# A change to a kernel

A Trainium2 kernel in raw Bass. Each change is traced through the code before it is run; then its result is given, and at the end why.

## The inputs

From the reference program:

~~~python
kernel_name = 'mk_decoder_postln_d1_seqx_r4_98a34b'
~~~

The reference program's inputs, by name, type and shape:

~~~text
x: float32 [4, 512, 256]
ctx_1024: float32 [4, 512, 256]
L0_attn_w_in: float32 [128, 256]
L0_attn_w_out: float32 [256, 128]
L0_attn_w_gate: float32 [256, 256]
L0_attn_b_gate: float32 [256]
L0_attn_log_decay: float32 [64]
L0_attn_frequency: float32 [64]
L0_attn_coupling: float32 [4, 16, 16]
L0_attn_w_mlp1: float32 [1024, 256]
L0_attn_b_mlp1: float32 [1024]
L0_attn_w_mlp2: float32 [256, 1024]
L0_attn_b_mlp2: float32 [256]
L0_attn_ln1_g: float32 [256]
L0_attn_ln1_b: float32 [256]
L0_attn_ln2_g: float32 [256]
L0_attn_ln2_b: float32 [256]
L0_xattn_wq_w: float32 [256, 256]
L0_xattn_wq_b: float32 [256]
L0_xattn_wk_w: float32 [256, 256]
L0_xattn_wk_b: float32 [256]
L0_xattn_wv_w: float32 [256, 256]
L0_xattn_wv_b: float32 [256]
L0_xattn_wo_w: float32 [256, 256]
L0_xattn_wo_b: float32 [256]
L0_ffn_Wr: float32 [48, 256]
L0_ffn_W1: float32 [48, 4, 256, 256]
L0_ffn_b1: float32 [48, 4, 256]
L0_ffn_W2: float32 [48, 4, 256, 64]
L0_ffn_b2: float32 [48, 4, 64]
~~~

## The kernel

This version passes the check below. Parts that the changes do not touch are left out, as marked.

~~~python
from contextlib import ExitStack
import numpy as np
import concourse.bass as bass
from concourse import mybir
F32 = mybir.dt.float32
BF16 = mybir.dt.bfloat16
U32 = mybir.dt.uint32
I32 = mybir.dt.int32
ALU = mybir.AluOpType
ACT = mybir.ActivationFunctionType
AX = mybir.AxisListType
P = 128
B, T, D = 4, 512, 256
# ... lines 14 to 24 left out
NPC = 3
NPR = 6
SK = NPR * HD
SX = SK + GH * NPC
# ... lines 29 to 32 left out
E, S = 48, 4
# ... lines 34 to 36 left out
NP = E // 2
RING = 6
# ... lines 39 to 84 left out
    def now(self, b, k):
        return (b * self.per + (self.per + k)) * self.unit
    def before(self, b, k):
        return (b * self.per + k) * self.unit
def build(nc, x, ctx_in, w_in, w_gate, w_out, coupling, w_mlp1, w_mlp2, w_q, w_kv, w_o, w_r,
# ... lines 90 to 92 left out
    b2_rows = nc.dram_tensor("b2_rows", (NP, NPC, 2, D), BF16, kind="Internal").ap()
    pieces = nc.dram_tensor("pieces", (2, NPC, KT, P, T), BF16, kind="Internal").ap()
    stack = ExitStack()
    with stack:
# ... lines 97 to 102 left out
        PS = stack.enter_context(nc.psum_tensor("PS", [P, 8 * 512], F32))
        def bank(n, k=1):
            return PS[:, n * 512:(n + k) * 512]
        X = sb("X", [P, B * TT, D])
# ... lines 107 to 127 left out
        nst = sb("nst", [P, 2, TT, GH, NPC], BF16)
# ... lines 129 to 160 left out
        ph_m = carve(C)
        mag = carve(1)
        xn1 = carve(TT * D).rearrange("p (t n) -> p t n", t=TT)
        used[0] = 0
        KTs = carve(NH * T // 2).bitcast(BF16).rearrange("p (h n) -> p h n", h=NH)
        QTs = carve(NH * T // 2).bitcast(BF16).rearrange("p (h n) -> p h n", h=NH)
        pbs = carve(2 * GH * T)
        pb = [pbs[:, n * GH * T:(n + 1) * GH * T].rearrange("p (h n) -> p h n", h=GH)
              for n in range(2)]
        oTs = carve(T)
        assert used[0] >= mlp_end
        aT = carve(KT * T).rearrange("p (k n) -> p k n", k=KT)
        Vb = carve(TT * NH * VW).rearrange("p (t h v) -> p t h v", t=TT, h=NH)
        prepared = used[0]
        kp = carve(NPC * KT * T // 2).bitcast(BF16).rearrange("p (c k n) -> p c k n", c=NPC, k=KT)
        kr = carve(KT * T).rearrange("p (k n) -> p k n", k=KT)
        cTs = [carve(KT * T).rearrange("p (k n) -> p k n", k=KT) for _ in range(2)]
        over = ring_a[:, 0, :]
        qp = over[:, 0:NPC * KT * T // 2].bitcast(BF16)\
            .rearrange("p (c k n) -> p c k n", c=NPC, k=KT)
        qr = over[:, NPC * KT * T // 2:NPC * KT * T // 2 + KT * T]\
            .rearrange("p (k n) -> p k n", k=KT)
        x2b = over[:, W1C:W1C + TT * D].rearrange("p (t n) -> p t n", t=TT)
        yr = Y[:, :, :].rearrange("p a d -> p (a d)")
        otok = yr[:, 1024:2048].rearrange("p (t n) -> p t n", t=TT)
        oT2 = yr[:, 2048:3072].rearrange("p (k n) -> p k n", k=KT)
        xs = yr[:, 3072:4096].rearrange("p (t n) -> p t n", t=TT)
        x2T = aT
        assert NPC * KT * T // 2 + KT * T <= W1C
        used[0] = 0
        slot = [ring_a[:, n, :] for n in range(3)] + [A[:, prepared:prepared + W1C + W2C]]
        slot += [carve(W1C + W2C) for _ in range(3)]
        assert used[0] <= prepared <= ARENA - W1C - W2C
        w1_of = [w[:, 0:W1C].rearrange("p (e k n) -> p e k n", e=2, k=KT) for w in slot]
        w2_of = [w[:, W1C:].rearrange("p (e s m k) -> p e s m k", e=2, s=S, m=M2 // P)
                 for w in slot]
        apart_sums = [slot[n][:, 0:B * TT * D].rearrange("p (a d) -> p a d", d=D)
                      for n in (RING - 1, 0)]
        x_flat = X[:, :, :].rearrange("p a d -> p (a d)")
        LG2 = yr[:, 0:1024]
        top_v = yr[:, 1024:1088]
        top_i = yr[:, 1088:1152].bitcast(U32)
        top_f = yr[:, 1152:1216]
        pick = yr[:, 1216:1280]
        sel_v = yr[:, 1280:1344]
        sel_i = yr[:, 1344:1408]
        far_v = yr[:, 1408:1472]
        near_v = yr[:, 1536:1600]
        far_i = yr[:, 1472:1536]
        smx = yr[:, 1792:1800]
        wcol = yr[:, 1800:1824]
        icol = yr[:, 1824:1848].bitcast(U32)
        jcol = yr[:, 1848:1872].bitcast(U32)
        icf = yr[:, 1872:1896]
        jcf = yr[:, 1896:1920]
        off = yr[:, 1920:1921]
        b1_s = yr[:, 2048:2432].rearrange("p (e c a) -> p e c a", e=NP, a=2)
        pair_of = yr[0:2 * NPC, 2432:2496].bitcast(BF16)
        HB = x_flat[:, 0:1024]
        hb = x_flat[:, 1024:2048]
        b2_s = [x_flat[0:2 * NPC, 2048 + n * D:2048 + n * D + D // 2].bitcast(BF16)
                for n in range(RING)]
        b2_f = over[0:E, W1C:W1C + D]
        b2_p = over[0:E, W1C + D:W1C + D + NPC * D // 2].bitcast(BF16)\
            .rearrange("p (c n) -> p c n", c=NPC)
        flat = [m[:, :, :].rearrange("p k n -> p (k n)") for m in (wkv_s, wq_s, wo_s)] + [row]
        free = [(m, a) for m in flat for a in range(0, m.shape[1], D)]
        def reuse():
            m, a = free.pop(0)
            return m[:, a:a + D]
        xg = [reuse() for _ in range(RING)]
        xgT = x_flat[:, 3584:3840].rearrange("p (k n) -> p k n", k=KT)
        ye = [reuse() for _ in range(RING)]
        small = reuse()
        sidx = [small[:, RING + n:RING + n + 1].bitcast(U32) for n in range(RING)]
        fstats = small[:, 128:128 + B * TT * 6].rearrange("p (a n) -> p a n", n=6)
        fmv = small[:, 32:32 + B * TT * 2].rearrange("p (a n) -> p a n", n=2)
        fve = small[:, 64:64 + B * TT]
        frstd = small[:, 80:80 + B * TT]
        fshift = small[:, 96:96 + B * TT]
        w_vec = sem("w_vec")
        w_in_s = sem("w_in_s")
        w_mix = sem("w_mix")
        w_gate_s = sem("w_gate_s")
        rows_in = sem("rows_in")
        w_mlp = sem("w_mlp")
        w_att = sem("w_att")
        consts = sem("consts")
        setup = sem("setup")
        trig = sem("trig")
        wc_mm = sem("wc_mm")
        x_in = signal("x_in", 1, 16)
        ln1 = signal("ln1", 2 * TT + TT)
        rs1 = signal("rs1", 2)
        xt1 = signal("xt1", 1)
        xe1 = signal("xe1", 2)
        beta = signal("beta", 2)
        rots = signal("rots", 5)
        gpre = signal("gpre", 1)
        gact = signal("gact", 1)
        yrot = signal("yrot", 2)
        hmm = signal("hmm", 1)
        hgs = signal("hgs", 1)
        res = signal("res", 3)
        ln2 = signal("ln2", 3 * TT)
        rs2 = signal("rs2", 2)
        xt2 = signal("xt2", 1)
        xe2 = signal("xe2", 2)
        m1 = signal("m1", MT)
        silu = signal("silu", MT)
        m2 = signal("m2", 1)
        ln3 = signal("ln3", 1 + 3 * TT)
        rs3 = signal("rs3", 2)
        c_in = [signal(f"c_in{n}", 1, 16) for n in range(2)]
        xs_in = signal("xs_in", 1, 16)
        xob = signal("xob", 1)
        xtp = signal("xtp", KT)
        xte = signal("xte", KT)
        kpr = signal("kpr", KT)
        qpr = signal("qpr", KT)
        ksa = signal("ksa", KT + 1)
        ksd = signal("ksd", KT + 1)
# ... lines 283 to 298 left out
        msk = signal("msk", NG * TT)
        pvs = signal("pvs", NG * TT)
        oev = signal("oev", NG)
        otp = signal("otp", NG)
        odv = signal("odv", NG * 2)
        o2t = signal("o2t", KT)
        o2e = signal("o2e", KT)
        omm = signal("omm", 2)
        ln4 = signal("ln4", 2 + 3 * TT)
        rs4 = signal("rs4", 2)
        x2t = signal("x2t", KT)
        x2e = signal("x2e", KT)
        lgm = signal("lgm", 1)
        lge = signal("lge", 1)
        x2o = signal("x2o", 2, 16)
        zsum = sem("zsum")
        b1_in = sem("b1_in")
        topk = sem("topk")
        wexp = sem("wexp")
        far_in = sem("far_in")
        icm = sem("icm")
        w1_ring = [signal(f"w1_ring{n}", 1, 16) for n in range(RING + 1)]
        w2_ring = [signal(f"w2_ring{n}", 1, 16) for n in range(RING + 1)]
        b_ring = [signal(f"b_ring{n}", 1, 16) for n in range(RING)]
        six = signal("six", 1)
        gathered = [sem(f"gathered{n}") for n in range(RING)]
        scattered = [sem(f"scattered{n}") for n in range(2)]
        apart_in = [sem(f"apart_in{n}") for n in range(B)]
        joined = sem("joined")
        xgt = signal("xgt", 1)
        xge = signal("xge", 1)
        h1m = signal("h1m", 2)
        hea = signal("hea", 1)
        hed = signal("hed", 1)
        htm = signal("htm", 2)
        hbs = signal("hbs", 2)
        gel = signal("gel", 2)
        y2m = signal("y2m", 1)
        yws = signal("yws", 2)
        fin_in = [sem(f"fin_in{n}") for n in range(B)]
        fsum = sem("fsum")
        fjoin = sem("fjoin")
        flast = sem("flast")
        fnorm = sem("fnorm")
        fstat = sem("fstat")
        fvar = sem("fvar")
        froot = sem("froot")
        fout = sem("fout")
        stored = sem("stored")
        vset = sem("vset")
        pool_held = sem("pool_held")
        dve_held = sem("dve_held")
        offs = sem("offs")
        b2_in = sem("b2_in")
        b2_split = sem("b2_split")
        b2_out = sem("b2_out")
        VALUES, CHOSEN, SHIFTED, ROWS, WEIGHED, TOPK = 22, 31, 33, 34, 39, 40
        CONSTS, SETUP = 11, 19
        def final_sum(b):
            return bank(b - 1, 2).rearrange("p (t d) -> p t d", d=D)
        def logit_rows(b):
            return slice(64, P) if isinstance(b, int) and b >= 2 else slice(0, 64)
        def chain(p):
            return (p % 2, p // 2) if p < APART else (0, p - APART // 2)
        x_v = x.rearrange("b (t p) d -> b p t d", p=P)
        ctx_v = ctx_in.rearrange("b (k p) t -> b p k t", p=P)
        pieces_v = [pieces[n].rearrange("c k p t -> p c k t") for n in range(2)]
        out_v = out.rearrange("b (t p) d -> p (b t) d", p=P)
        x2_v = x2_rows.rearrange("(p b t) d -> b p t d", p=P, b=B)
        sums_v = sums.rearrange("(a p b t) d -> a b p t d", p=P, b=B, a=4)
        sums_all = sums.rearrange("(a p n) d -> a p n d", p=P, a=4)
        def wide(ap, n):
            return ap.unsqueeze(1).to_broadcast([ap.shape[0], n, ap.shape[1]])
        spare_banks = [5, 7]
        score_banks, exp_banks = (0, 1, 2), (3, 4)
        def spare(k):
            return bank(spare_banks[k % 2])
        def slots(b, do, first=False, last=False):
            for g in range(NG):
                prev = (b, g - 1) if g > 0 else None if first else (b - 1, NG - 1)
                then = (b, g + 1) if g + 1 < NG else None if last else (b + 1, 0)
                for j in range(TT):
                    steps = [], [], [], []
                    for n, names in enumerate(TASKS.get((g, j), ())):
                        steps[n].extend((name, b + ahead, k) for name, k, ahead in names
                                        if not (first and ahead < 0 or last and ahead > 0))
                    do(b, g, j, prev, then, *steps)
        early = [(name, 0, k) for name in ("query_in", "key") for k in range(KT)]
        middle = [("split_k", 0, 0), ("query", 0, 0), ("query", 0, 1), ("split_q", 0, 0)]
        late = [(name, 0, k) for *_, name, k, ahead in IN_TIME if name == "value" and ahead > 0]
        finish = [(name, B - 1, k) for *_, name, k, ahead in IN_TIME if ahead < 0]
        block = stack.enter_context(nc.Block())
        @block.sync
        def _(sp):
            sp.sem_inc(x_in.s, 16)
            sp.dma_start(X[:, 0:TT, :], x_v[0]).then_inc(x_in.s, 16)
            sp.dma_start(wi_s, w_in.rearrange("(k p) n -> p k n", p=P)).then_inc(w_in_s, 16)
            sp.dma_start(wg_s, w_gate.rearrange("(k p) n -> p k n", p=P)).then_inc(w_gate_s, 16)
            sp.wait_ge(x_in.s, x_in.now(0, 1))
            sp.dma_start(X[:, TT:2 * TT, :], x_v[1]).then_inc(x_in.s, 16)
            sp.dma_start(wm1_s, w_mlp1.rearrange("(k p) n -> p k n", p=P)).then_inc(w_mlp, 16)
            sp.dma_start(wm2_s, w_mlp2.rearrange("(k p) n -> p k n", p=P)).then_inc(w_mlp, 16)
            with sp.Fori(2, B) as b:
                sp.wait_ge(x_in.s, x_in.before(b, 1))
                sp.dma_start(X[:, bass.ts(b, TT), :], x_v[b]).then_inc(x_in.s, 16)
            sp.dma_start(row[:, R_M2:RCOLS], rows[:, R_M2:].to_broadcast([P, RCOLS - R_M2]))\
                .then_inc(rows_in, 16)
            sp.dma_start(wkv_s[:], w_kv.rearrange("(k p) n -> p k n", p=P)).then_inc(w_att, 16)
            sp.dma_start(wq_s[:], w_q.rearrange("(k p) n -> p k n", p=P)).then_inc(w_att, 16)
            sp.dma_start(wo_s[:], w_o.rearrange("(k p) n -> p k n", p=P)).then_inc(w_att, 16)
            sp.dma_start(wr_s[:], w_r.rearrange("(k p) n -> p k n", p=P)).then_inc(w_att, 16)
            sp.wait_ge(x_in.s, x_in.now(B - 1, 1))
            sp.wait_ge(rows_in, 16)
            sp.wait_ge(w_mlp, 32)
            sp.wait_ge(w_att, 64)
            def weights(u, p, first=True, second=True):
                if first:
                    sp.dma_start(slot[u][:, 0:W1C], experts[p][:, 0:W1C])\
                        .then_inc(w1_ring[u].s, 16)
                if second:
# ... lines 419 to 438 left out
            def tokens_in(b):
                sp.wait_ge(xtp.s, xtp.before(b, KT))
                sp.dma_start(xs, X[:, bass.ts(b, TT), :]).then_inc(xs_in.s, 16)
# ... lines 442 to 471 left out
            sp.wait_ge(b2_split, 2 * NPC - 1)
            for c in range(NPC):
                sp.dma_start(b2_rows[:, c], b2_p[:, c, :]).then_inc(b2_out, 16)
            key_out(0)
            context_in(1)
            tokens_in(1)
            sp.wait_ge(b2_out, 16 * NPC)
            sp.wait_ge(m1.s, m1.now(B - 1, MT))
            keys_in(0, 0)
            query_out(0)
            queries_in(0, 0)
            keys_in(0, 1)
            queries_in(0, 1)
            sp.wait_ge(m2.s, m2.now(B - 1, 1))
            for g in (2, 3):
                keys_in(0, g)
                queries_in(0, g)
            for b in range(B - 1):
                for g in kq_in:
                    sp.wait_ge(g.s, g.now(b, NRD))
                query_out(b + 1)
                key_out(b + 1)
                if b + 2 < B:
                    tokens_in(b + 2)
                    context_in(b + 2)
                for g in (0, 1):
                    keys_in(b + 1, g)
                    queries_in(b + 1, g)
                if b > 0:
                    outputs(b - 1)
                for g in (2, 3):
                    keys_in(b + 1, g)
                    queries_in(b + 1, g)
            weights(0, 0, second=False)
            sp.wait_ge(vpr.s, vpr.now(B - 1, 2))
            weights(3, 3)
            outputs(B - 2)
            outputs(B - 1)
            for g in w1_ring + w2_ring + b_ring:
                sp.sem_inc(g.s, 16)
            sp.wait_ge(lge.s, lge.now(B - 1, 1))
            sp.dma_start(b1_s, b1).then_inc(b1_in, 16)
            sp.wait_ge(x2o.s, x2o.now(B - 1, 2))
            sp.wait_ge(x2t.s, x2t.now(B - 1, KT))
            for u in range(RING):
                if u not in (1, 2, 3):
                    weights(u, u, first=(u > 0))
                sp.dma_start(b2_s[u], b2_rows[u].rearrange("c e d -> (c e) d")).then_inc(b_ring[u].s, 16)
            weights(RING, NP - 1)
            def refill(r, ring):
                for u in ring:
                    sp.wait_ge(h1m.s, h1m.now((r - 1) * RING + u, 2))
                    weights(u, r * RING + u, second=False)
                    sp.wait_ge(y2m.s, y2m.now((r - 1) * RING + u, 1))
                    weights(u, r * RING + u, first=False)
                    sp.dma_start(b2_s[u], b2_rows[r * RING + u].rearrange("c e d -> (c e) d")).then_inc(b_ring[u].s, 16)
            with sp.Fori(1, NP // RING - 1) as r:
                refill(r, range(RING))
            refill(NP // RING - 1, range(RING - 1))
            sp.wait_ge(y2m.s, y2m.now(NP - RING - 1, 1))
            sp.dma_start(b2_s[RING - 1],
                         b2_rows[NP - 1].rearrange("c e d -> (c e) d")).then_inc(b_ring[RING - 1].s, 16)
            sp.wait_ge(scattered[1], 16 * APART // 2)
            for b in range(B):
                tiles = slice(b * TT, (b + 1) * TT)
                sp.wait_ge(y2m.s, y2m.now(NP - RING + b, 1))
                sp.dma_start(apart_sums[0][:, tiles, :], sums_v[2, b]).then_inc(apart_in[b], 16)
                sp.wait_ge(h1m.s, h1m.now(NP - RING + b + 2, 2))
                sp.dma_start(apart_sums[1][:, tiles, :], sums_v[3, b]).then_inc(apart_in[b], 16)
            sp.wait_ge(scattered[0], 16 * (NP - APART // 2))
            for b in range(B):
                sp.dma_start(X[:, b * TT:(b + 1) * TT, :], sums_v[0, b]).then_inc(fin_in[b], 16)
                sp.dma_start(Y[:, b * TT:(b + 1) * TT, :], sums_v[1, b]).then_inc(fin_in[b], 16)
            for n, b in enumerate(FINAL[:-1]):
                sp.wait_ge(fout, (n + 1) * TT)
                sp.dma_start(out_v[:, b * TT:(b + 1) * TT, :], X[:, b * TT:(b + 1) * TT, :])\
                    .then_inc(stored, 16)
            sp.wait_ge(fnorm, 2)
            sp.dma_start(out_v[:, B * TT - 2:B * TT, :], X[:, B * TT - 2:B * TT, :])\
                .then_inc(stored, 16)
            sp.wait_ge(stored, 16 * (B + 1))
        @block.gpsimd
        def _(pool):
            for g in (rs1, yrot, res, rs2, rs3):
                pool.sem_inc(g.s, g.per)
            step = [0]
            def const(ins):
                step[0] += 1
                ins.then_inc(consts, 1)
            def settle():
                pool.wait_ge(consts, step[0])
            const(pool.memset(ident[:], 0.0))
            const(pool.memset(identb[:], 0.0))
            const(pool.memset(causal[:], 0.0))
            const(pool.memset(mhalf[:], -0.5))
            const(pool.memset(zrow[:], 0.0))
            const(pool.memset(decay, 1.0))
            const(pool.iota(ph_i, pattern=[[1, C]], base=0, channel_multiplier=0))
            settle()
            for m in (ident, identb):
                const(pool.affine_select(out=m[:], in_=m[:], compare_op=ALU.not_equal, fill=1.0,
                                         base=0, pattern=[[-1, P]], channel_multiplier=1))
            const(pool.affine_select(out=causal[:], in_=causal[:],
                                     compare_op=ALU.is_ge, fill=NEG, base=0,
                                     pattern=[[-1, P]], channel_multiplier=1))
            settle()
            const(pool.memset(decay.rearrange("p (n c) -> p n c", c=C)[:, :, C - 1:C], 0.0))
            def root(norm, rs, b, k):
                pool.wait_ge(norm.s, norm.now(b, k))
                pool.sem_inc(pool_held, 1)
                pool.tensor_scalar(ve[:], mv[:, :, 1], EPS, None, ALU.add).then_inc(rs.s, 1)
                pool.wait_ge(rs.s, rs.now(b, 1))
                pool.tensor_tensor(rstd[:], ve[:], mhalf[:], ALU.pow).then_inc(rs.s, 1)
            def rotated(b, beside=False):
                pool.wait_ge(rots.s, rots.now(b, 5))
                pool.wait_ge(hmm.s, hmm.before(b, 1))
                y3 = ysc.rearrange("p (n c) -> p n c", c=C)
                pool.tensor_tensor(yc.rearrange("p (n c) -> p n c", c=C), y3,
                                   wide(cos_t[:], NCH), ALU.mult).then_inc(yrot.s, 1)
                if beside:
                    return
                pool.tensor_tensor(ys.rearrange("p (n c) -> p n c", c=C), y3,
                                   wide(sin_t[:], NCH), ALU.mult).then_inc(yrot.s, 1)
            def ahead(b):
                xb, yb = X[:, bass.ts(b, TT), :], Y[:, bass.ts(b, TT), :]
                pool.wait_ge(ln2.s, ln2.now(b, 3 * TT))
                pool.sem_inc(pool_held, 1)
                pool.tensor_tensor(xb, xb, yb, ALU.add).then_inc(res.s, 1)
                pool.wait_ge(res.s, res.now(b, 2))
# ... lines 601 to 618 left out
            for c in range(NPC):
                pool.tensor_copy(b2_p[:, c, :], b2_f).then_inc(b2_split, 1)
                pool.wait_ge(b2_split, 2 * c + 1)
                if c + 1 < NPC:
# ... lines 623 to 643 left out
            def with_bias(b):
                xb = X[:, bass.ts(b, TT), :]
# ... lines 646 to 671 left out
            pool.memset(pair_of, 0.0).then_inc(offs, 1)
            for c in range(NPC):
                pool.wait_ge(offs, 3 + c)
                pool.affine_select(out=pair_of, in_=pair_of, compare_op=ALU.not_equal, fill=1.0,
# ... lines 676 to 683 left out
            def gather(p, u, again=False):
# ... lines 685 to 687 left out
                pool.indirect_dma_start(
                    xg[u], None, x2_rows,
                    bass.IndirectOffsetOnAxis(ap=icol[:, p:p + 1], axis=0))\
                    .then_inc(gathered[u], 16)
            def rows_of(p, u):
                pool.tensor_copy(sidx[u % RING], jcol[:, bass.ds(p, 1)]).then_inc(six.s, 1)
            def scatter(p, u):
# ... lines 695 to 699 left out
                pool.wait_ge(yws.s, p + 3)
                pool.sem_inc(pool_held, 1)
                pool.indirect_dma_start(
                    sums, bass.IndirectOffsetOnAxis(ap=sidx[u], axis=0), ye[u], None,
# ... lines 704 to 708 left out
            for p in range(NP):
                scatter(p, p % RING)
                if p + RING < NP:
                    gather(p + RING, p % RING, again=True)
                if p + 1 < NP:
# ... lines 714 to 736 left out
        def _(dve):
# ... lines 738 to 791 left out
            link(dve.tensor_copy(wc_s, bank(0).rearrange("p (k n) -> p k n", k=2)))
            assert step[0] == SETUP, step
            def rotate(b):
                ps0 = bank(2).rearrange("p (n c) -> p n c", c=C)
                ps1 = bank(3).rearrange("p (n c) -> p n c", c=C)
# ... lines 797 to 811 left out
            def gate_in(b):
# ... lines 813 to 815 left out
                dve.tensor_tensor(gz, bank(6, 2).rearrange("p (t n) -> p t n", t=TT),
                                  wide(row[:, R_GATE:R_GATE + D], TT), ALU.add)\
                    .then_inc(gpre.s, 1)
            def gate_out(b):
                dve.wait_ge(gact.s, gact.now(b, 1))
                dve.wait_ge(hmm.s, hmm.now(b, 1))
                dve.tensor_tensor(hg, bank(2, 2).rearrange("p (t n) -> p t n", t=TT), gz,
                                  ALU.mult).then_inc(hgs.s, 1)
            def residual(b):
                dve.wait_ge(hgs.s, hgs.now(b, 1))
                dve.tensor_tensor(Y[:, bass.ts(b, TT), :], X[:, bass.ts(b, TT), :], hg,
# ... lines 827 to 831 left out
            def ln_out(b):
                dve.wait_ge(res.s, res.now(b, 3))
                dve.wait_ge(m2.s, m2.now(b, 1))
                xb = X[:, bass.ts(b, TT), :]
                dve.tensor_tensor(xb, bank(6, 2).rearrange("p (t n) -> p t n", t=TT), xb,
# ... lines 837 to 899 left out
            def maxima(group, banks):
                for i, u, heads in banks:
# ... lines 902 to 907 left out
                    dve.tensor_reduce(Mx[:, g % 2, i, heads[0]:heads[-1] + 1],
                                      bank(score_banks[(g * NSH + u) % 3])[:, 0:len(heads) * w]
# ... lines 910 to 936 left out
            def dve_output(b, m):
# ... lines 938 to 941 left out
                dve.tensor_tensor(x2b[:, 2 * m:2 * m + 2, :],
                                  spare(m).rearrange("p (t n) -> p t n", t=2),
                                  X[:, bass.ds(b * TT + 2 * m, 2), :], ALU.add).then_inc(ln4.s, 1)
# ... lines 945 to 987 left out
            for m in range(2):
# ... lines 989 to 994 left out
                dve.tensor_tensor(x2b[:, pair, :], bank(m).rearrange("p (t n) -> p t n", t=2),
# ... lines 996 to 1006 left out
            for g in (hed, hbs, yws):
# ... lines 1008 to 1013 left out
            dve.wait_ge(lge.s, lge.now(B - 1, 1))
            for r in range(CAP // 8):
                v = top_v[:, 8 * r:8 * r + 8]
                then(dve.max(v, LG2))
                then(dve.max_index(top_i[:, 8 * r:8 * r + 8], v, LG2))
                if r + 1 < CAP // 8:
                    then(dve.match_replace(LG2, v, LG2, NEG))
            lo = slice(0, 64)
            tile_of = far_v
            then(dve.tensor_scalar(tile_of, top_i, float(1 / P), 0.5 / P - 0.5, ALU.mult, ALU.add))
            then(dve.tensor_scalar(tile_of, tile_of, ROUND, ROUND, ALU.add, ALU.subtract))
            then(dve.scalar_tensor_tensor(top_f, tile_of, 1.0 / (B * TT) - P, top_i, ALU.mult,
                                          ALU.add))
            then(dve.tensor_scalar(far_i[lo, :], top_f[64:P, ::-1], 0.5, None, ALU.add))
            then(dve.tensor_tensor(sel_i[lo, :], top_f[lo, :], far_i[lo, :], ALU.subtract))
            dve.wait_ge(far_in, 1)
            then(dve.tensor_tensor(pick[lo, :], top_v[lo, :], near_v[lo, :], ALU.is_ge))
            then(dve.tensor_tensor(sel_i[lo, :], sel_i[lo, :], pick[lo, :], ALU.mult))
            then(dve.tensor_tensor(sel_i[lo, :], sel_i[lo, :], far_i[lo, :], ALU.add))
            assert steps[0] == CHOSEN, steps
            then(dve.tensor_tensor(sel_v[lo, :], top_v[lo, :], near_v[lo, :], ALU.max))
            then(dve.tensor_scalar(smx[lo, 1:2], top_v[lo, 0:1], near_v[lo, CAP - 1:CAP], -1.0,
                                   ALU.max, ALU.mult))
            assert steps[0] == SHIFTED, steps
            rows_at = bank(0)[:, 32:32 + NP]
            dve.wait_ge(icm, 1)
            then(dve.tensor_scalar(icol, rows_at, float(B * TT), None, ALU.mult))
            assert steps[0] == ROWS, steps
            dve.wait_ge(offs, 4)
            then(dve.tensor_scalar(jcf, rows_at, float(B * TT), off, ALU.mult, ALU.add))
            apart = jcf.rearrange("p (n a) -> p n a", a=2)[:, 0:APART // 2, 1]
            then(dve.tensor_scalar(apart, apart, float(2 * B * T), None, ALU.add))
            then(dve.tensor_copy(jcol, jcf))
            dve.wait_ge(wexp, 1)
            then(dve.reciprocal(smx[lo, 3:4], smx[lo, 2:3]))
            then(dve.tensor_scalar(sel_v[lo, :], sel_v[lo, :], smx[lo, 3:4], None, ALU.mult))
            assert steps[0] == WEIGHED, steps
            dve.wait_ge(icm, 2)
            then(dve.tensor_copy(wcol, bank(0)[:, 0:NP]))
            assert steps[0] == TOPK, steps
            dve.wait_ge(b1_in, 16)
            def second_half(p):
                dve.wait_ge(h1m.s, h1m.now(p, 2))
                dve.wait_ge(htm.s, htm.before(p, 2))
                dve.tensor_copy(HB[:, 512:1024], bank(2)).then_inc(hed.s, 1)
            def hidden_bias(p):
                for a in range(2):
                    dve.wait_ge(htm.s, htm.now(p, a + 1))
                    if a == 0:
                        dve.wait_ge(y2m.s, y2m.before(p, 1))
                    dve.tensor_tensor(
                        hb[:, a * 512:(a + 1) * 512].rearrange("p (c n) -> p c n", c=8),
                        bank(3 + a).rearrange("p (c n) -> p c n", c=8),
                        b1_s[:, bass.ds(p, 1), 4 * a:4 * a + 4, :]
                        .rearrange("p e c a -> p (e c a)").unsqueeze(2).to_broadcast([P, 8, CAP]),
                        ALU.add).then_inc(hbs.s, 1)
            def weigh(p, u, free):
                dve.wait_ge(y2m.s, y2m.now(p, 1))
                if free is not None:
                    dve.wait_ge(*free)
                dve.tensor_scalar(ye[u % RING], bank(5 + u % 2)[:, 0:D], wcol[:, bass.ds(p, 1)],
                                  None, ALU.mult).then_inc(yws.s, 1)
            def join(b):
                dve.wait_ge(apart_in[b], 32)
                part = [m[:, b * TT:(b + 1) * TT, :] for m in apart_sums]
                dve.tensor_tensor(part[0], part[0], part[1], ALU.add).then_inc(joined, 1)
            second_half(0)
            hidden_bias(0)
            for u in range(RING):
                second_half(u + 1)
                hidden_bias(u + 1)
                weigh(u, u, None)
            with dve.Fori(1, NP // RING - 1) as r:
                for u in range(RING):
                    p = r * RING + u
                    second_half(p + 1)
                    weigh(p, u, (scattered[u % 2], 16 * (3 * r + u // 2 - 2)))
                    hidden_bias(p + 1)
            for u in range(RING):
                p = NP - RING + u
                home, ahead = chain(p - RING)
                if p + 1 < NP:
                    second_half(p + 1)
                weigh(p, u, (scattered[home], 16 * (ahead + 1)))
                if p + 1 < NP:
                    hidden_bias(p + 1)
                if u >= RING - B:
                    join(u - RING + B)
            for n, b in enumerate(FINAL):
                tiles = slice(b * TT, (b + 1) * TT)
                if n < 2:
                    xb = X[:, tiles, :]
                    dve.wait_ge(fin_in[b], 32)
                    dve.tensor_tensor(xb, xb, Y[:, tiles, :], ALU.add).then_inc(fsum, 1)
                    dve.wait_ge(joined, B)
                    dve.wait_ge(fsum, 2 * n + 1)
                    dve.tensor_tensor(xb, xb, apart_sums[0][:, tiles, :], ALU.add)\
                        .then_inc(fsum, 1)
                    dve.wait_ge(fsum, 2 * n + 2)
                    xb = [X[:, t, :] for t in range(b * TT, (b + 1) * TT)]
                else:
                    dve.wait_ge(fjoin, n - 1)
                    xb = [final_sum(b)[:, t, :] for t in range(TT)]
                for t in range(TT):
                    dve.bn_stats(fstats[:, b * TT + t, :], xb[t]).then_inc(fstat, 1)
                for t in range(TT):
                    dve.wait_ge(fstat, n * TT + t + 1)
                    dve.bn_aggr(fmv[:, b * TT + t, :], fstats[:, b * TT + t, :]).then_inc(fvar, 1)
            last = slice((B - 1) * TT, B * TT)
            dve.wait_ge(fvar, B * TT)
            dve.tensor_scalar(fve[:, last], fmv[:, last, 1], EPS, None, ALU.add).then_inc(flast, 1)
            dve.tensor_scalar(fshift[:, last], fmv[:, last, 0], -1.0, None, ALU.mult)\
                .then_inc(flast, 1)
            dve.wait_ge(froot, 4 * (B - 1) + 1)
            for t in range(B * TT - 2, B * TT):
                dve.tensor_scalar(X[:, t, :], final_sum(B - 1)[:, t % TT, :], fmv[:, t, 0:1],
                                  frstd[:, t:t + 1], ALU.subtract, ALU.mult).then_inc(fnorm, 1)
        @block.scalar
        def _(act):
            for g in (xe1, gact, xe2, silu):
                act.sem_inc(g.s, g.per)
# ... lines 1135 to 1141 left out
            def turned(xT, xt, xe, used, g, be, b, at):
                act.wait_ge(xt.s, xt.now(b, 1))
                act.wait_ge(*used)
                for k in range(KT):
                    act.activation(xT[:, k, :], bank(at + k), ACT.Identity,
# ... lines 1147 to 1155 left out
            def hidden(b, tiles):
                for m in tiles:
                    act.wait_ge(m1.s, m1.now(b, m + 1))
                    act.wait_ge(m2.s, m2.before(b, 1))
                    act.activation(hid[:, m, :], bank(HIDDEN[m % 4]), ACT.Silu,
# ... lines 1161 to 1199 left out
            def act_logits(b, k):
                act.wait_ge(lgm.s, lgm.now(b, 1))
                at = b % 2 if isinstance(b, int) else b
                act.activation(LG2[logit_rows(b), bass.ts(at, T)], spare(0)[logit_rows(b), :],
# ... lines 1204 to 1210 left out
            def exponentials(b, g, j):
                w = T - j * P
                t = g * TT + j
                for n, heads in enumerate(SHARED[j], FIRST[j]):
# ... lines 1215 to 1218 left out
                    act.activation(
                        pb[j % 2][:, heads[0]:heads[-1] + 1, 0:w],
                        bank(exp_banks[(g * NSH + n) % 2])[:, 0:len(heads) * w]
# ... lines 1222 to 1224 left out
            def group_out(b, g):
                act.wait_ge(otp.s, otp.now(b, g) if g > 0 else otp.before(b, NG))
                act.wait_ge(pvs.s, pvs.now(b, TT * (g + 1)))
                act.activation(oTs, bank(6), ACT.Copy).then_inc(oev.s, 1)
# ... lines 1229 to 1269 left out
            def tokens(p):
                act.wait_ge(xgt.s, xgt.now(p, 1))
                act.wait_ge(h1m.s, h1m.before(p, 2))
                act.activation(xgT.rearrange("p k n -> p (k n)"), bank(0)[:, 0:KT * P], ACT.Copy)\
                    .then_inc(xge.s, 1)
            def first_half(p):
                act.wait_ge(h1m.s, h1m.now(p, 1))
                act.wait_ge(htm.s, htm.before(p, 1))
                act.activation(HB[:, 0:512], bank(1), ACT.Copy).then_inc(hea.s, 1)
# ... lines 1279 to 1287 left out
            with act.Fori(0, NP // RING - 1) as r:
# ... lines 1289 to 1293 left out
            for u in range(RING):
                p = NP - RING + u
                if p + 1 < NP:
                    first_half(p + 1)
                if p + 2 < NP:
                    tokens(p + 2)
                if p + 1 < NP:
# ... lines 1301 to 1315 left out
        def _(pe):
            for g in (xt1, beta, hmm, xt2, m1, m2):
                pe.sem_inc(g.s, g.per)
            def run_idle(n, at):
                for _ in range(n):
                    pe.matmul(bank(at), identb[:], wide(ident[:].bitcast(BF16), 2), start=True,
                              stop=True, skip_group_check=True)
            def turn(ln, xt, src, b, at, read):
                pe.wait_ge(*read)
                for t in range(TT):
                    pe.wait_ge(ln.s, ln.now(b, 2 * TT + t + 1))
                    for j in range(KT):
                        mm = pe.transpose(bank(at + j)[:, t * P:(t + 1) * P],
# ... lines 1329 to 1334 left out
            def project(b, free=None):
                pe.wait_ge(xe1.s, xe1.now(b, KT))
                pe.wait_ge(hgs.s, hgs.before(b, 1))
                for v in range(2):
                    for k in range(KT):
                        mm = pe.matmul(bank(2 + v), wi_s[:, k, v * P:(v + 1) * P], xT1[:, k, :],
# ... lines 1341 to 1358 left out
            def expand(b, tiles):
                pe.wait_ge(xe2.s, xe2.now(b, KT))
                for m in tiles:
                    pe.wait_ge(silu.s, silu.before(b, MT + m - 3) if m < 4 else silu.now(b, m - 3))
                    for k in range(KT):
                        mm = pe.matmul(bank(HIDDEN[m % 4]), wm1_s[:, k, m * P:(m + 1) * P],
# ... lines 1365 to 1454 left out
            def scores(group, banks):
                for i, u, heads in banks:
# ... lines 1457 to 1464 left out
                    o = bank(score_banks[(g * NSH + u) % 3])
                    pe.matmul(o[:, 0:len(heads) * w].rearrange("p (h n) -> p h n", h=len(heads))
                              [:, :, i * P:w], identb[:], wide(causal[:], len(heads)),
                              start=True, stop=False, skip_group_check=True)
                    for a, h in enumerate(heads):
                        mm = pe.matmul(o[:, a * w:(a + 1) * w],
                                       QTs[0:SK, g * GH + h, i * P:(i + 1) * P],
                                       KTs[0:SK, g * GH + h, 0:w], start=False, stop=True,
                                       skip_group_check=True)
# ... lines 1474 to 1481 left out
            def shifted(b, g, j):
                w = T - j * P
                for n, heads in enumerate(SHARED[j], FIRST[j]):
# ... lines 1485 to 1490 left out
                    for a, h in enumerate(heads):
                        mm = pe.matmul(bank(exp_banks[(g * NSH + n) % 2])[:, a * w:(a + 1) * w],
# ... lines 1493 to 1496 left out
            def values(b, g, j):
# ... lines 1498 to 1502 left out
                for h in range(GH):
                    mm = pe.matmul(bank(6)[VW * h:VW * (h + 1), j * P:T], Vb[:, j, g * GH + h, :],
# ... lines 1505 to 1536 left out
            def output_half(k):
# ... lines 1538 to 1540 left out
                for m in range(2):
                    for t in range(2):
                        mm = pe.matmul(bank(m)[:, t * D:(t + 1) * D],
                                       oT2[:, k, (2 * m + t) * P:(2 * m + t + 1) * P],
                                       wo_s[:, k, :], start=(k == 0 and t == 0), stop=(k == 1),
                                       skip_group_check=True)
# ... lines 1547 to 1603 left out
            run_idle(24, 2)
            o = [take(k, x2e, x2e.now(B - 1, KT)) for k in range(KT)]
            for t in range(TT):
                pe.wait_ge(ln4.s, ln4.now(B - 1, 2 + 2 * TT + t + 1))
                for k in range(KT):
                    mm = pe.transpose(o[k][:, t * P:(t + 1) * P], x2b[:, t, k * P:(k + 1) * P],
                                      ident[:])
                    if t == TT - 1:
                        mm.then_inc(x2t.s, 1)
            run_idle(3, 2)
            pe_logits(B - 1, 0)
            for g in (xgt, h1m, htm, y2m):
                pe.sem_inc(g.s, g.per)
            pe.wait_ge(topk, VALUES)
            run_idle(7, 7)
            pe.wait_ge(topk, CHOSEN)
            for a in range(2):
                half = slice(32 * a, 32 * a + 32)
                mm = pe.matmul(bank(0)[CAP * a:CAP * a + CAP, 32:64], sel_i[half, :],
                               ident[half, half], start=True, stop=True)
            mm.then_inc(icm, 1)
            run_idle(2, 7)
            pe.wait_ge(topk, WEIGHED)
            for a in range(2):
                half = slice(32 * a, 32 * a + 32)
                mm = pe.matmul(bank(0)[CAP * a:CAP * a + CAP, 0:32], sel_v[half, :],
                               ident[half, half], start=True, stop=True)
            mm.then_inc(icm, 1)
            run_idle(6, 7)
            pe.wait_ge(topk, TOPK)
            pe.wait_ge(lge.s, lge.now(B - 1, 1))
            def tokens(p, u, r):
                pe.wait_ge(gathered[u], 16 * (r + 1))
                pe.wait_ge(xge.s, xge.before(p, 1))
                for k in range(KT):
                    mm = pe.transpose(bank(0)[:, k * P:(k + 1) * P],
                                      xg[u][:, k * P:(k + 1) * P], ident[:])
                mm.then_inc(xgt.s, 1)
            def first(p, u, r):
                pe.wait_ge(xge.s, xge.now(p, 1))
                pe.wait_ge(w1_ring[u].s, w1_ring[u].now(r, 1))
                for n in range(2):
                    pe.wait_ge((hea, hed)[n].s, (hea, hed)[n].before(p, 1))
                    for k in range(KT):
                        for e in range(2):
                            mm = pe.matmul(bank(1 + n)[CAP * e:CAP * (e + 1), :],
                                           xgT[:, k, CAP * e:CAP * (e + 1)],
                                           w1_of[u][:, e, k, n * 512:(n + 1) * 512],
                                           start=(k == 0), stop=(k == KT - 1))
                    mm.then_inc(h1m.s, 1)
            def across(p):
                for a in range(2):
                    pe.wait_ge((hea, hed)[a].s, (hea, hed)[a].now(p, 1))
                    pe.wait_ge(hbs.s, hbs.before(p, a + 1))
                    for c in range(4):
                        n = 4 * a + c
                        mm = pe.transpose(bank(3 + a)[:, c * P:(c + 1) * P],
                                          HB[:, n * P:(n + 1) * P], ident[:])
                    mm.then_inc(htm.s, 1)
            def second(p, u, r, weights=None):
                pe.wait_ge(b_ring[u].s, b_ring[u].now(r, 1))
                y = bank(5 + u % 2)
                v, filling = weights or (u, r)
                pe.wait_ge(w2_ring[v].s, w2_ring[v].now(filling, 1))
                pe.wait_ge(gel.s, gel.now(p, 2))
                pe.wait_ge(yws.s, p + 1)
                pe.matmul(y[:, 0:D], pair_of, b2_s[u], start=True, stop=False,
                          skip_group_check=True)
                for sl in range(S):
                    for m in range(M2 // P):
                        c = sl * (M2 // P) + m
                        for e in range(2):
                            mm = pe.matmul(y[CAP * e:CAP * (e + 1), sl * KO:(sl + 1) * KO],
                                           hb[:, c * P + CAP * e:c * P + CAP * (e + 1)],
                                           w2_of[v][:, e, sl, m, :], start=False,
                                           stop=(m == M2 // P - 1), skip_group_check=True)
                mm.then_inc(y2m.s, 1)
            def join_part(b, n, part):
                rows_of = slice(b * TT + 2 * n, b * TT + 2 * n + 2)
                return pe.matmul(bank(b - 1 + n), ident[:],
                                 part[:, rows_of, :].rearrange("p t d -> p (t d)"),
                                 start=(part is not X and part is not Y), stop=(part is Y),
                                 skip_group_check=True)
            pe.wait_ge(offs, 3 + NPC)
            tokens(0, 0, 0)
            first(0, 0, 0)
            tokens(1, 1, 0)
            across(0)
            with pe.Fori(0, NP // RING - 1) as r:
                for u in range(RING):
                    p = r * RING + u
                    v = (u + 1) % RING
                    first(p + 1, v, r + (u + 1) // RING)
                    tokens(p + 2, (u + 2) % RING, r + (u + 2) // RING)
                    second(p, u, r)
                    across(p + 1)
            r = NP // RING - 1
            for u in range(RING):
                p = NP - RING + u
                if p + 1 < NP:
                    first(p + 1, *((u + 1, r) if p + 1 < NP - 1 else (RING, 0)))
                if p + 2 < NP:
                    tokens(p + 2, (u + 2) % RING, r + (u + 2) // RING)
                second(p, u, r, (RING, 0) if p == NP - 1 else None)
                if p + 1 < NP:
                    across(p + 1)
            pe.wait_ge(yws.s, NP + 2)
            pe.wait_ge(joined, B)
            for b in (1, 3):
                for n in range(2):
                    join_part(b, n, apart_sums[0])
            for b in (1, 3):
                pe.wait_ge(fin_in[b], 32)
                for n in range(2):
                    join_part(b, n, X)
                    mm = join_part(b, n, Y)
                mm.then_inc(fjoin, 1)
def kernel(**inputs):
    from concourse import bacc as _bacc
    from concourse.bass_utils import run_bass_kernel_spmd as _run
    i = {k: np.asarray(v) for k, v in inputs.items()}
    w = lambda n: i["L0_" + n]
    col = lambda v: v.reshape(-1, P).T
    twice = lambda v: np.concatenate([v, v])[:, None]
    swap = lambda m: np.concatenate([m[NK:], m[:NK]])
    none = np.zeros((D, 32 - NP), np.float32)
    by_part = lambda m: m.reshape(KT, 2 * GH, HD, -1).swapaxes(1, 2).reshape(m.shape)
    def blocks(m):
        out = np.zeros((P, P), m.dtype)
# ... lines 1733 to 1736 left out
    w1 = w("ffn_W1").reshape(NP, 2, S, KT, P, M2).transpose(0, 4, 1, 3, 2, 5).reshape(NP, P, W1C)
    w2 = w("ffn_W2").reshape(NP, 2, S, M2 // P, P, KO).transpose(0, 4, 1, 2, 3, 5)\
        .reshape(NP, P, W2C)
    arrays = {
# ... lines 1741 to 1756 left out
        "b1": w("ffn_b1").reshape(NP, 2, S * M2 // P, P).transpose(3, 0, 2, 1),
        "b2": w("ffn_b2").reshape(NP, 2, D),
# ... lines 1759 to 1767 left out
~~~

## The check

Each version is built for the chip and then run in the instruction-level simulator with its race detector on. The run must end, and the outputs must be finite and agree with the reference within bounds. A version can fail by a data race, a semaphore race, a deadlock, NaN or inf, wrong values, a read of memory that it has not written, or a refusal by the build. The simulator fills memory that was never written with NaN and refuses most reads of bytes that still belong to an earlier tile.

## Change 1, to the kernel above

~~~diff
--- before.py
+++ after.py
@@ -218,8 +218,9 @@
         pair_of = yr[0:2 * NPC, 2432:2496].bitcast(BF16)
         HB = x_flat[:, 0:1024]
         hb = x_flat[:, 1024:2048]
-        b2_s = [x_flat[0:2 * NPC, 2048 + n * D:2048 + n * D + D // 2].bitcast(BF16)
-                for n in range(RING)]
+        b2_both = [x_flat[0:2 * NPC, 2048 + n * D:2048 + (n + 1) * D].bitcast(BF16)
+                   for n in range(RING // 2)]
+        b2_s = [b2_both[n // 2][:, n % 2 * D:(n % 2 + 1) * D] for n in range(RING)]
         b2_f = over[0:E, W1C:W1C + D]
         b2_p = over[0:E, W1C + D:W1C + D + NPC * D // 2].bitcast(BF16)\
             .rearrange("p (c n) -> p c n", c=NPC)
@@ -356,6 +357,8 @@
         CONSTS, SETUP = 11, 19
         def final_sum(b):
             return bank(b - 1, 2).rearrange("p (t d) -> p t d", d=D)
+        def second_out(u):
+            return bank(5 + u // 2)[:, u % 2 * D:(u % 2 + 1) * D]
         def logit_rows(b):
             return slice(64, P) if isinstance(b, int) and b >= 2 else slice(0, 64)
         def chain(p):
@@ -1071,7 +1074,7 @@
                 dve.wait_ge(y2m.s, y2m.now(p, 1))
                 if free is not None:
                     dve.wait_ge(*free)
-                dve.tensor_scalar(ye[u % RING], bank(5 + u % 2)[:, 0:D], wcol[:, bass.ds(p, 1)],
+                dve.tensor_scalar(ye[u % RING], second_out(u), wcol[:, bass.ds(p, 1)],
                                   None, ALU.mult).then_inc(yws.s, 1)
             def join(b):
                 dve.wait_ge(apart_in[b], 32)
@@ -1661,14 +1664,16 @@
                                           HB[:, n * P:(n + 1) * P], ident[:])
                     mm.then_inc(htm.s, 1)
             def second(p, u, r, weights=None):
-                pe.wait_ge(b_ring[u].s, b_ring[u].now(r, 1))
-                y = bank(5 + u % 2)
+                y = second_out(u)
                 v, filling = weights or (u, r)
                 pe.wait_ge(w2_ring[v].s, w2_ring[v].now(filling, 1))
                 pe.wait_ge(gel.s, gel.now(p, 2))
-                pe.wait_ge(yws.s, p + 1)
-                pe.matmul(y[:, 0:D], pair_of, b2_s[u], start=True, stop=False,
-                          skip_group_check=True)
+                if u % 2 == 0:
+                    pe.wait_ge(b_ring[u].s, b_ring[u].now(r, 1))
+                    pe.wait_ge(b_ring[u + 1].s, b_ring[u + 1].now(r, 1))
+                    pe.wait_ge(yws.s, p + 1)
+                    pe.matmul(bank(5 + u // 2), pair_of, b2_both[u // 2], start=True, stop=False,
+                              skip_group_check=True)
                 for sl in range(S):
                     for m in range(M2 // P):
                         c = sl * (M2 // P) + m
~~~

### Trace

1. The diff, hunk by hunk.
 - `b2_both`: three views of 6 partitions x 512 bf16 at `x_flat` columns 2048, 2304 and 2560; `b2_s[n]` becomes a 256-element half of one.
 - `second_out(u)`: bank `5 + u // 2`, half `u % 2`.
 - `weigh`: reads `second_out(u)` instead of `bank(5 + u % 2)[:, 0:D]`.
 - `second`: the bias matmul runs only for even `u`, over a whole bank with N = 512; the waits on `b_ring[u]` and `yws` move under `u % 2 == 0`, and a wait on `b_ring[u + 1]` is added there.

2. Space for `b2_both`. D is 256, so each view is 256 fp32 words, or 512 bf16. The last one covers columns 2560 to 2816. `hb` ends at 2048 and `xgT` starts at 3584. The old views ran up to 2048 + 5*256 + 128 = 3456, so the new ones lie inside that range. The six DMAs still write `b2_s[0..5]`, and each pair of halves fills one `b2_both`. No byte read by the new matmul lacks a writer.

3. Operand legality. `pair_of` has 6 partitions and 128 columns. The moving operand has 6 partitions and 512 columns, and the output is 512 fp32, exactly one 2 KiB bank. Both inputs are bf16, and the banks are 5, 6 and 7. Legal.

4. Does the shared bank break accumulation? The even matmul has `start=True` over the bank's 512 columns and all 128 partitions. The Trainium skill's PSUM page says this clears the bits of bank x written quadrants and sets those it writes. Every later matmul, even or odd, has `start=False` and adds to its own half. No second `start=True` hits the bank until the next round, so the odd half keeps its bias. The bias columns 256:512 come from `b2_s[u + 1]`, the right pair. The values are sound.

5. Is the bias refilled too early, or never? In round r, `refill` waits for `y2m` of `(r - 1) * RING + u` before loading `b2_s[u]`. For u = 0, that is after the bias matmul which read both halves. For u = 1 the load follows `y2m` of the odd pair, later still. The new wait on `b_ring[u + 1].now(r, 1)` at p = 6 needs the refill of slot 1, which needs `y2m` of p = 1; that is issued on PE well before p = 6. At p = NP - 2 = 22, `b_ring[5]` in the last round needs `y2m` of p = 17, also earlier. No cycle arises, and a later increment cannot overtake a wait, since each follows that slot's previous `y2m`.

6. Reuse of a half across rounds. `yws` has per 2 and its pre-increment is consistent with `scatter`'s `p + 3`: after `weigh(k)` it stands at k + 3. An even `second(p)` waits for p + 1, which is `weigh(p - 2)`. At p = 6 that means `weigh(4)`; bank 5 was last read by `weigh(0)` and `weigh(1)`. DVE is strict FIFO, so both are past. The same holds at p = 8 for bank 6 and p = 10 for bank 7. Overwriting across rounds closes.

7. Bank 7 is newly used for results. Before the loop, PE itself ran `run_idle(6, 7)` there, and the new writes follow on the same engine. The final joins use `bank(b - 1 + n)` for b in 1 and 3, that is banks 0 to 3, so they do not meet banks 5 to 7.

8. Within a pair, does PE write the odd half while DVE reads the even half of the same bank? Previously p and p + 1 used banks 5 and 6 alternately. Now `weigh(0)` reads bank 5 columns 0:256 and `second(1)` writes bank 5 columns 256:512. The PSUM page says a TensorE write and a VectorE read in one bank x quadrant collide even at disjoint columns. The `yws` wait for odd p is gone, and the old one at p = 1 would have been for 2, met by the initial value.

9. What orders them indirectly? `second(1)` waits on `w2_ring[1]` and `gel.now(1, 2)`. The printed `gel` wait depends, through lines left out, on the hidden bias of pair 1. In a middle trip, p = 6, DVE's order is `second_half(7)`, `weigh(6, ...)`, `hidden_bias(7)`. `weigh(6)` therefore precedes the `hbs` increments of 7 on the FIFO engine, and `second(7)` follows them by `gel`. The last round, p = 18 to 23, has the same order: `weigh` before `hidden_bias`. Those rounds are covered.

10. The first round is different: `second_half(u + 1)`, `hidden_bias(u + 1)`, `weigh(u, u, None)`. At u = 0 the increments for `hidden_bias(1)` come before `weigh(0)`, so `gel.now(1, 2)` can be met with `weigh(0)` still unread. The other PE waits between `second(0)` and `second(1)` are in `across(1)`, `first(2)` and `tokens(3)`. `first(2)` waits on `hed.before(2, 1)`, the increment of `second_half(1)`, also ahead of `weigh(0)`. `across(1)` waits on `hbs.before`, belonging to pair 0. `tokens(3)` needs `gathered[3]` and the preceding `xge`. None of the printed waits carries the completion of `weigh(0)`.

11. The same gap at u = 2 and 4: `weigh(2)` against `second(3)` in bank 6, and `weigh(4)` against `second(5)` in bank 7. In time, `weigh(0)` is short and runs while ACT makes the second half of `gel(1)`, so actual overlap may be rare; order is nevertheless not established.

12. Forecast. Addresses, bias values, refills and slot reuse close. The remaining fault is a PE write beside a DVE read of one PSUM bank in the first round, with no semaphore path from `weigh(even)` to `second(odd)`. A detector that judges by ordering should report it at pair 0 and 1; one that judges only by actual overlap or by byte columns could let it through.

Verdict before the run: it fails with a data race (chance of passing: 36 in 100).

### Result

The version failed with a data race.

~~~text
PsumBankConflict: PSUM bank conflict (core 0): PE WRITE(PS) and the earlier DVE READ(PS) both use PSUM bank 5, partitions 0-31, and nothing orders them: the earlier instruction is DVE instruction #633 and engine PE is only synchronized with DVE instructions through #632.
Prior Instruction I-2828 : DVE TensorScalarPtr wait:S[y2m]>=2 out=[dt.float32@wo_s_set:[[512, 128], [1, 256]]] in=[dt.float32@PS_set+2560:[[4096, 128], [1, 256]], dt.float32@Y_set+1800:[[4096, 128], [1, 1]]] op0=AluOpType.mult reverse0=False op1=AluOpType.bypass reverse1=False apply_transpose=False is_tensor_scalar_addr=False is_scalar_tensor_tensor=False is_tensor_tensor_scan=False negate_second_output=False  update:S[yws]++1
Current Instruction I-6954 :  PE Matmult wait:S[gel]>=R[PE_tmp_6951] out=[dt.float32@PS_set+2816:[[4096, 64], [1, 64]]] in=[dt.float32@ring_a_set+9216:[[15360, 128], [1, 64]], dt.float32@X_set+1024:[[4096, 128], [1, 64]]] start_tensor_calc=False stop_tensor_calc=False tile_size=(128, 64) tile_position=(0, 0) 
~~~

## Why change 1 failed

Another version passed the same check. Against the failing version (the hunks that bear on the fault; 2 others are left out):

~~~diff
--- before.py
+++ after.py
@@ -357,8 +356,6 @@
         CONSTS, SETUP = 11, 19
         def final_sum(b):
             return bank(b - 1, 2).rearrange("p (t d) -> p t d", d=D)
-        def second_out(u):
-            return bank(5 + u // 2)[:, u % 2 * D:(u % 2 + 1) * D]
         def logit_rows(b):
             return slice(64, P) if isinstance(b, int) and b >= 2 else slice(0, 64)
         def chain(p):
@@ -1074,7 +1072,7 @@
                 dve.wait_ge(y2m.s, y2m.now(p, 1))
                 if free is not None:
                     dve.wait_ge(*free)
-                dve.tensor_scalar(ye[u % RING], second_out(u), wcol[:, bass.ds(p, 1)],
+                dve.tensor_scalar(ye[u % RING], bank(5 + u % 2)[:, 0:D], wcol[:, bass.ds(p, 1)],
                                   None, ALU.mult).then_inc(yws.s, 1)
             def join(b):
                 dve.wait_ge(apart_in[b], 32)
@@ -1664,16 +1662,14 @@
                                           HB[:, n * P:(n + 1) * P], ident[:])
                     mm.then_inc(htm.s, 1)
             def second(p, u, r, weights=None):
-                y = second_out(u)
+                pe.wait_ge(b_ring[u].s, b_ring[u].now(r, 1))
+                y = bank(5 + u % 2)
                 v, filling = weights or (u, r)
                 pe.wait_ge(w2_ring[v].s, w2_ring[v].now(filling, 1))
                 pe.wait_ge(gel.s, gel.now(p, 2))
-                if u % 2 == 0:
-                    pe.wait_ge(b_ring[u].s, b_ring[u].now(r, 1))
-                    pe.wait_ge(b_ring[u + 1].s, b_ring[u + 1].now(r, 1))
-                    pe.wait_ge(yws.s, p + 1)
-                    pe.matmul(bank(5 + u // 2), pair_of, b2_both[u // 2], start=True, stop=False,
-                              skip_group_check=True)
+                pe.wait_ge(yws.s, p + 1)
+                pe.matmul(y[:, 0:D], pair_of, b2_s[u], start=True, stop=False,
+                          skip_group_check=True)
                 for sl in range(S):
                     for m in range(M2 // P):
                         c = sl * (M2 // P) + m
~~~

`second_out(u)` puts pairs 0 and 1 into the two halves of bank 5. In the first DVE round, `hidden_bias(u + 1)` comes before `weigh(u, u, None)`. `second(1)` waits for `gel.now(1, 2)`, whose link to `hidden_bias(1)` is likely but left out, and so not for `weigh(0)`. For odd `u` the change also skips `pe.wait_ge(yws.s, p + 1)`.

The message fits. The DVE read waits for `S[y2m]>=2`, which is `y2m.now(0, 1)`, and starts at PS+2560, bank 5 column 0. The PE write starts at PS+2816, bank 5 column 256, with `start_tensor_calc=False`: a weight matmul of `second(1)`. PE is synchronized through #632 and the read is #633.

The deciding rule is in the message and in the Trainium skill's PSUM page: a TensorE write and a VectorE read in one bank and quadrant conflict, even at disjoint columns.

The repair returns to `bank(5 + u % 2)` in `weigh` and `second` and waits on `yws` for every pair. Pair 1 then writes bank 6 beside the read of bank 5, and `second(2)` waits for `yws` 3, the end of `weigh(0)`. That cures it, and it is what protected the original. No chip was run; by that page, an overlap there raises `PSUM_COLLISION` and can spoil the read.

The trace in hindsight. Step 10 decided it, after step 8 stated the bank rule: in the first round `hidden_bias(1)` precedes `weigh(0)`, so no printed wait of `second(1)` covers that read. The recount agrees: `hed.before(2, 1)` is 3, reached by `second_half(1)`, and `hbs.before(1, 2)` is 4, reached by `hidden_bias(0)`.

The result settles the doubt in step 12: the checker judged by bank and by order, although the columns were disjoint. Step 9 rested on left-out lines for the path from `hbs` to `gel`, and step 6 on the left-out initial `yws` increment. The timing remark in step 11, "actual overlap may be rare", was a guess. Its further pairs, 2 with 3 and 4 with 5, are not run; the passing version does not have them, since consecutive pairs use different banks.

To carry over. When two consecutive matmul results are packed into halves of one PSUM bank, check that the second result's writes wait for the reader of the first, or that this reader waits for both results. Check the peeled first round on its own, because the reader may be issued there in a different order than in the loop.
